# A change to a kernel

A Trainium2 kernel in Tile. Each change is traced through the code before it is run; then its result is given, and at the end why.

## The inputs

From the reference program:

~~~python
kernel_name = 'mk_metaformer_d2_conv_nchw128_0a6681'
~~~

The reference program's inputs, by name, type and shape:

~~~text
x: float32 [2, 128, 64, 64]
L0_conv_b1_offw: float32 [2, 128, 1, 1]
L0_conv_b1_offb: float32 [2]
L0_conv_b1_modw: float32 [1, 128, 1, 1]
L0_conv_b1_modb: float32 [1]
L0_conv_b1_regw: float32 [256, 128, 1, 1]
L0_conv_b1_gng: float32 [256]
L0_conv_b1_gnb: float32 [256]
L0_conv_b2_offw: float32 [2, 128, 1, 1]
L0_conv_b2_offb: float32 [2]
L0_conv_b2_modw: float32 [1, 128, 1, 1]
L0_conv_b2_modb: float32 [1]
L0_conv_b2_regw: float32 [256, 128, 1, 1]
L0_conv_b2_gng: float32 [256]
L0_conv_b2_gnb: float32 [256]
L0_conv_b3_offw: float32 [18, 128, 3, 3]
L0_conv_b3_offb: float32 [18]
L0_conv_b3_modw: float32 [9, 128, 3, 3]
L0_conv_b3_modb: float32 [9]
L0_conv_b3_regw: float32 [256, 128, 3, 3]
L0_conv_b3_gng: float32 [256]
L0_conv_b3_gnb: float32 [256]
L0_conv_b4_offw: float32 [98, 128, 7, 7]
L0_conv_b4_offb: float32 [98]
L0_conv_b4_modw: float32 [49, 128, 7, 7]
L0_conv_b4_modb: float32 [49]
L0_conv_b4_regw: float32 [256, 128, 7, 7]
L0_conv_b4_gng: float32 [256]
L0_conv_b4_gnb: float32 [256]
L0_conv_pool_w: float32 [256, 128, 1, 1]
L0_conv_pool_gng: float32 [256]
L0_conv_pool_gnb: float32 [256]
L0_conv_fuse_w: float32 [128, 1280, 1, 1]
L0_conv_fuse_gng: float32 [128]
L0_conv_fuse_gnb: float32 [128]
L0_ffn_router_w: float32 [128, 8]
L0_ffn_router_b: float32 [8]
L0_ffn_expert_w: float32 [8, 128, 128]
L0_ffn_expert_b: float32 [8, 128]
L1_conv_in_proj_w: float32 [512, 128]
L1_conv_dwconv_w: float32 [512, 1, 5, 5]
L1_conv_conv1d_w: float32 [256, 1, 4]
L1_conv_conv1d_b: float32 [256]
L1_conv_x_proj_w: float32 [40, 256]
L1_conv_dt_proj_w: float32 [256, 8]
L1_conv_dt_proj_b: float32 [256]
L1_conv_A_log: float32 [256, 16]
L1_conv_D: float32 [256]
L1_conv_out_proj_w: float32 [128, 256]
L1_conv_ca_fc1_w: float32 [16, 256]
L1_conv_ca_fc2_w: float32 [256, 16]
L1_conv_sa_conv_w: float32 [1, 2, 7]
L1_ffn_gate_w: float32 [64, 128]
L1_ffn_gate_b: float32 [64]
L1_ffn_weight1: float32 [64, 129, 512]
L1_ffn_weight2: float32 [64, 513, 128]
~~~

## The kernel

This version passes the check below. Parts that the changes do not touch are left out, as marked.

~~~python
import functools
from collections import deque
from contextlib import ExitStack
from itertools import chain
import concourse.bass as bass
import concourse.tile as tile
from concourse import mybir
from concourse._compat import with_exitstack
F32 = mybir.dt.float32
I32 = mybir.dt.int32
AF = mybir.ActivationFunctionType
ALU = mybir.AluOpType
AX = mybir.AxisListType
PSUM = bass.MemoryType.PSUM
ET = mybir.EngineType
DRAM = bass.MemoryType.DRAM
P = 128
B = 2
C = 128
H = W = 64
N = H * W
NT = N // P
GT = 4
OT = 2
# ... lines 25 to 27 left out
NG = NT // GT
BRANCH = [(1, 0), (1, 0), (3, 1), (7, 3)]
TAPS = [(j, ky, kx, p) for j, (k, p) in enumerate(BRANCH) for ky in range(k) for kx in range(k)]
NTAP = len(TAPS)
FIRST = [0, 1, 2, 11]
NO = 3 * NTAP
TW = H + 3
E0 = 8
E1 = 64
HID = 512
DS = 16
LC = 512
# ... lines 40 to 55 left out
class Env:
    def __init__(self, tc, ctx, d):
        self.tc, self.nc, self.d = tc, tc.nc, d
        cp = ctx.enter_context(tc.tile_pool(name="const", bufs=1))
        nc = self.nc
        self.ident = cp.tile([P, P], F32, name="ident")
        nc.sync.dma_start(out=self.ident, in_=d["c_ident"])
        self.gm16 = cp.tile([P, P], F32, name="gm16")
        nc.scalar.dma_start(out=self.gm16, in_=d["c_gm16"])
        self.gm8 = cp.tile([P, P], F32, name="gm8")
        nc.scalar.dma_start(out=self.gm8, in_=d["c_gm8"])
        self.zero = cp.tile([P, 512], F32, name="zero")
        nc.vector.memset(self.zero, 0.0)
# ... lines 69 to 74 left out
def token_norm_gen(env, pool, tag, src, dst, eps):
    nc = env.nc
    st = pool.tile([P, GT, 6], F32, name=tag + "_st", tag=tag + "_st")
    mv = pool.tile([P, GT, 2], F32, name=tag + "_mv", tag=tag + "_mv")
    rs = pool.tile([P, GT], F32, name=tag + "_rs", tag=tag + "_rs")
    for j in range(GT):
        nc.vector.bn_stats(st[:, j, :], src[:, j, :])
        nc.vector.bn_aggr(mv[:, j, :], st[:, j, :])
    yield from rstd_gen(nc, rs, mv[:, :, 1], eps)
    for j in range(GT):
        nc.vector.tensor_scalar(
            dst[:, j, :], src[:, j, :], mv[:, j, 0:1], rs[:, j : j + 1], ALU.subtract, ALU.mult
        )
    yield
def token_norm(*args):
    for _ in token_norm_gen(*args):
        pass
def transpose4(nc, ident, ps, srcs):
    for j, s in enumerate(srcs):
        nc.tensor.transpose(ps[:, j, :], s, ident)
def group_coefs_gen(env, pool, pp, mv, gamma, beta, gm, k, eps, tag):
    nc = env.nc
    new = lambda t: pool.tile([P, k], F32, name=f"{tag}_{t}", tag=f"{tag}_{t}")
    m, v, mg, d, sc, sh = (new(t) for t in ("m", "v", "mg", "d", "sc", "sh"))
# ... lines 99 to 101 left out
    for _ in range(4):
# ... lines 103 to 105 left out
    nc.vector.tensor_tensor(d, d, d, ALU.mult)
    nc.vector.tensor_tensor(d, d, mv[:, :, 1], ALU.add)
    nc.tensor.matmul(ps[:, 1, :], gm, d, start=True, stop=True)
    for _ in range(4):
# ... lines 110 to 113 left out
    nc.vector.tensor_tensor(sc, v, gamma, ALU.mult)
    nc.vector.tensor_tensor(d, mg, sc, ALU.mult)
    nc.vector.tensor_tensor(sh, beta, d, ALU.subtract)
    return sc, sh
class Side:
    def __init__(self):
        self.todo = deque()
    def add(self, *gens):
        self.todo.extend(gens)
    def step(self):
        while self.todo:
            try:
                return next(self.todo[0]) or SMALL
            except StopIteration:
                self.todo.popleft()
        return 0.0
    def drain(self):
        while self.todo:
            self.step()
def mixed(gens, n):
    todo, live = deque(gens), deque()
    while todo or live:
        if todo and len(live) < n:
            live.append(todo.popleft())
        gen = live.popleft()
        try:
            weight = next(gen)
            live.append(gen)
# ... lines 142 to 154 stand in the diff
        self.gn = wp.tile([P, 2, 10], F32, name="gn")
        self.gnf = wp.tile([P, 2], F32, name="gnf")
        self.stats = [wp.tile([P, 8, NG, 6], F32, name=f"stats{b}") for b in range(B)]
        self.xm = [wp.tile([P, 1], F32, name=f"xm{b}") for b in range(B)]
        self.table = [self.dp.tile([TW * TW, 4 * C], F32, name=f"table{b}", tag=f"table{b}") for b in range(B)]
        self.yd = [self.dp.tile([8, P, N], F32, name=f"yd{b}", tag=f"yd{b}") for b in range(B)]
        self.xp = [self.dp.tile([P, H + 6, W + 6], F32, name=f"xp{b}", tag=f"xp{b}") for b in range(B)]
        self.fd = [self.dp.tile([P, N], F32, name=f"fd{b}", tag=f"fd{b}") for b in range(B)]
        dram = lambda name, shape, dt: self.dp.tile(shape, dt, name=name, tag=name)
        self.w4d = {(1, g): dram(f"w4d{g}", [P, GT, NTAP, 4], F32) for g in range(NG)}
        self.idxd = {(1, g): dram(f"idxd{g}", [P, GT, NTAP], I32) for g in range(NG)}
        self.normed = set()
    def open_offsets(self, pool):
        wp = pool("l0a", 1)
        self.wa = wp.tile([P, 5, 10, 147], F32, name="wa")
        self.wb = wp.tile([P, 5, 5, 147], F32, name="wb")
        self.wc = wp.tile([P, 5, 5, NO], F32, name="wc")
        self.obias = wp.tile([P, NO], F32, name="obias")
        self.base = wp.tile([P, 4, NTAP], F32, name="base")
        self.xd = wp.tile([P, 3, XR, XC], F32, name="xd")
        self.yd0 = wp.tile([P, 3, 7, XC], F32, name="yd0")
        self.yd1 = wp.tile([P, 3, 6, XC], F32, name="yd1")
        self.padc = [wp.tile([P, 8, W + 6], F32, name=f"padc{i}") for i in range(2)]
        self.xsum = wp.tile([P, NG], F32, name="xsum")
        self.sp = pool("l0n", 1)
        self.op = pool("l0o", 1)
    def load_weights(self):
# ... lines 182 to 190 left out
        for r, at in ((0, 0), (2, 26)):
# ... lines 192 to 196 left out
        base, row = d["c_base"], OT * 2 * NTAP
        for il in range(4):
            own = self.base[il * 32 : (il + 1) * 32]
            at = base.offset + (il % 2) * 2 * NTAP
            load(own[:, 0:2, :], bass.AP(base.tensor, at, [[0, 32], [W * row, 2], [1, NTAP]]))
            at = base.offset + NTAP
            load(own[:, 2:4, :], bass.AP(base.tensor, at, [[2 * row, 32], [row, 2], [1, NTAP]]))
# ... lines 204 to 226 left out
        self.env.nc.sync.dma_start(out=self.regw[c], in_=self.env.d["regw"][:, c * CH : (c + 1) * CH, :])
    def zero_table(self, b):
        nc, z = self.env.nc, self.env.zero
        flat = self.table[b].rearrange("r e -> (r e)")
        n = TW * 4 * C // P
        for y in (0, TW - 2):
            to = flat[y * P * n : (y + 2) * P * n].rearrange("(t p n) -> p t n", t=2, p=P)
            nc.sync.dma_start(out=to, in_=z[:, :n].unsqueeze(1).to_broadcast([P, 2, n]))
        yield
        to = bass.AP(flat.tensor, flat.offset + (2 * TW - 2) * 4 * C, [[TW * 4 * C, H], [4 * C, 4], [1, 4 * C]])
        nc.sync.dma_start(out=to, in_=z[:H, :].unsqueeze(1).to_broadcast([H, 4, 4 * C]))
        yield
        for y in (0, 3 + H):
            nc.sync.dma_start(
                out=self.xp[b][:, y : y + 3, :], in_=z[:, : 3 * (W + 6)].rearrange("p (y x) -> p y x", y=3)
            )
    def norm(self, b, pp, tag):
        yield from self.zero_table(b)
        yield from mixed([self.norm_group(b, g, self.sp, pp, tag, slack=2) for g in range(NG)], 2)
        yield from self.norm_end(b)
    def norm_group(self, b, g, sp, pp, tag, xc=None, xn=None, slack=0):
        env, nc = self.env, self.env.nc
        tab = self.table[b].rearrange("(y x) e -> y x e", x=TW)
        xp = self.xp[b]
        if xc is None:
            xc = sp.tile([P, 512], F32, name=f"xc{g % 2}")
# ... lines 253 to 255 left out
        pt = pp.tile([P, GT, P], F32, name="nrm_pt", tag=tag)
        transpose4(nc, env.ident, pt, [xc[:, j * P : (j + 1) * P] for j in range(GT)])
        if xn is None:
            xn = sp.tile([P, GT, C], F32, name=f"xn{g % 2}")
        nc.scalar.copy(xn, pt)
        for _ in range(2 + slack):
            yield
        yield from token_norm_gen(env, sp, f"n0{g % 2}" if slack else "n0", xn, xn, 1e-6)
        pb = pp.tile([P, GT, P], F32, name="pad_pt", tag=tag)
        transpose4(nc, env.ident, pb, [xn[:, j, :] for j in range(GT)])
        at = self.padc[g % 2][:, :, 3 : 3 + W]
# ... lines 267 to 277 left out
        for _ in range(2 + slack):
# ... lines 279 to 281 left out
    def norm_end(self, b):
        nc = self.env.nc
        xm = self.xm[b]
# ... lines 285 to 288 left out
    def offset_stream(self, runs, ahead=None):
        nc = self.env.nc
        arith = iter(())
        todo = deque()
        def piece():
            nonlocal arith
            if todo:
                wait, fs = todo[0]
                if wait:
                    todo[0] = wait - 1, fs
# ... lines 299 to 307 left out
        for b, g, dst in runs:
# ... lines 309 to 322 left out
            run = {}
# ... lines 324 to 326 left out
            for fill in FILLS:
                self.p_f.rotate(-1)
                po = self.p_f[0].tile([P, 2, NO], F32, name="po")
# ... lines 330 to 345 left out
        for _ in arith:
# ... lines 347 to 350 left out
        self.env.nc.sync.dma_start(out=stage, in_=self.xp[b][:, y0 : y0 + XR, :])
# ... lines 352 to 378 left out
    def products(self, po, name, wins):
# ... lines 380 to 392 left out
        taps.sort(key=lambda t: -rank(*t[2:]))
        todo = []
# ... lines 395 to 408 left out
    def combine(self, fill, po, run, g, idx, w4, store):
        nc = self.env.nc
        two = lambda ap: ap.unsqueeze(1).to_broadcast([P, 2, NO])
        add = lambda out, x, y: nc.vector.tensor_tensor(out, x, y, ALU.add)
# ... lines 413 to 416 left out
        def new(other):
            run["raw"] = self.op.tile([P, OT, NO], F32, name="raw")
            add(run["raw"], run["to"], two(other))
        def first():
            run["to"] = self.op.tile([P, OT, NO], F32, name="to")
# ... lines 422 to 436 left out
    def corners(self, y0, py, raw, idx, w4, store):
        nc, sp = self.env.nc, self.op
        yxm = sp.tile([P, 3, OT, NTAP], F32, name="yxm")
        for i, (k, _) in enumerate(BRANCH):
# ... lines 441 to 475 left out
        row = sp.tile([P, n], F32, name="row")
# ... lines 477 to 500 left out
    def run(self, build, after):
        env, tc, nc = self.env, self.env.tc, self.env.nc
        pools = lambda ctx: lambda name, bufs, **kw: ctx.enter_context(tc.tile_pool(name=name, bufs=bufs, **kw))
        with ExitStack() as ctx:
# ... lines 505 to 510 left out
            first = ctx.enter_context(ExitStack())
# ... lines 512 to 518 left out
            with (
                tc.tile_pool(name="nrm", bufs=3) as sp,
                tc.tile_pool(name="nrmp", bufs=4, space=PSUM) as pp,
            ):
# ... lines 523 to 528 left out
                xn = self.vp.tile([P, GT, 4 * C], F32, name="v")
# ... lines 530 to 557 left out
            def more():
# ... lines 559 to 561 left out
            conv, rest = Side(), Side()
# ... lines 563 to 575 left out
            conv.drain()
# ... lines 577 to 579 left out
            side = ctx.enter_context(tc.tile_pool(name="l0ps", bufs=2, space=PSUM))
            rest.add(after(0, side))
            cur = self.load_group(1, 0)
            for g in range(NG):
                nxt = self.load_group(1, g + 1) if g + 1 < NG else None
                self.sample(1, g, *cur, conv, rest, 2, lambda: nxt)
# ... lines 586 to 600 left out
    def sample(self, b, g, idx, w4, conv, rest, pace, after):
        env, nc = self.env, self.env.nc
# ... lines 603 to 616 left out
        if not self.held:
            self.held.append(fetch(idx, 0))
        for br, (k, _) in enumerate(BRANCH):
            for t in range(FIRST[br], FIRST[br] + k * k):
# ... lines 621 to 624 left out
                if t + 1 < NTAP:
                    self.held.append(fetch(idx, t + 1))
                elif after():
                    self.held.append(fetch(after()[0], 0))
                v = self.held.popleft()
                v4 = v.rearrange("p j (q c) -> p j q c", q=4)
                w = pw[:, :, tw, :].unsqueeze(3).to_broadcast([P, GT, 4, C])
                nc.vector.tensor_tensor(v4, v4, w, ALU.mult)
# ... lines 633 to 635 left out
                pt = self.p_t.tile([P, GT, P], F32, name="pst")
                transpose4(nc, env.ident, pt, [v4[:, j, 0, :] for j in range(GT)])
                st = self.stp.tile([P, 512], F32, name="st", bufs=3)
                nc.scalar.copy(st, pt.rearrange("p j t -> p (j t)"))
                self.late.append(functools.partial(self.product, b, g, br, t, st))
                if len(self.late) > 2:
                    self.late.popleft()()
# ... lines 643 to 646 left out
                conv.step()
                for _ in range(pace):
                    rest.step()
    def product(self, b, g, br, t, st):
        nc = self.env.nc
        self.made[b] += 1
        first, last = t == FIRST[br], t == FIRST[br] + BRANCH[br][0] ** 2 - 1
        if first:
            self.out = [self.p_o.tile([P, 512], F32, name="out") for _ in range(2)]
        for half in range(2):
            nc.tensor.matmul(
# ... lines 658 to 660 left out
                start=first,
                stop=last,
            )
        c = t // CH
        if t % CH == CH - 1 and not (b == B - 1 and g == NG - 1 and c + 3 >= NCH):
            self.pending.append((4, functools.partial(self.load_chunk, (c + 3) % NCH)))
        if last:
            for half in range(2):
                r = 2 * br + half
                ys = self.stp.tile([P, 512], F32, name="ys", bufs=4)
# ... lines 671 to 679 stand in the diff
        nc.sync.dma_start(out=fw, in_=d["fuse_w"])
        nc.sync.dma_start(out=pw, in_=d["pool_w"])
        mv = fp.tile([P, 10, 2], F32, name="mv")
        while self.made[b] < NG * NTAP or self.pending:
            yield
        for i in range(8):
            nc.vector.bn_aggr(mv[:, i, :], stats[:, i, :, :])
            if i % 4 == 3:
# ... lines 688 to 690 left out
        for half in range(2):
            nc.tensor.matmul(px[:, half : half + 1], pw[:, half * P : (half + 1) * P], xm, start=True, stop=True)
        nc.vector.tensor_copy(mv[:, 8:10, 0], px)
        yield
        coefs = group_coefs_gen(env, fp, pp, mv, self.gn[:, 0, :], self.gn[:, 1, :], env.gm16, 10, 1e-5, "ga")
        sc, sh = yield from coefs
        x5 = fp.tile([P, 2], F32, name="x5")
        nc.vector.tensor_tensor(x5, mv[:, 8:10, 0], sc[:, 8:10], ALU.mult)
        nc.vector.tensor_tensor(x5, x5, sh[:, 8:10], ALU.add)
# ... lines 700 to 704 left out
        fv = fp.tile([P, 1], F32, name="fv")
        nc.vector.tensor_copy(fv, pf)
        yield
        nk = N // cs
        fst = fp.tile([P, nk, 6], F32, name="fst")
        def fetch(g):
            if g < nk:
                ycs[g] = sp.tile([P, 8, cs], F32, name="yc", bufs=2)
                cut = slice(g * cs, (g + 1) * cs)
                nc.sync.dma_start(out=ycs[g], in_=self.yd[b][:, :, cut].rearrange("r p t -> p r t"))
        ycs = {}
        fetch(0)
        for _ in range(3):
            yield
        held = deque()
        for g in range(nk):
            cut = slice(g * cs, (g + 1) * cs)
            yc = ycs.pop(g)
            fetch(g + 1)
            po = ps([P, cs], "pfo")
            for i in range(10):
                if i >= 2:
                    nc.tensor.matmul(po, fw[:, i - 2, :], yc[:, i - 2, :], start=i == 2, stop=i == 9)
                if i < 8:
                    nc.scalar.activation(
# ... lines 730 to 736 stand in the diff
            nc.scalar.activation(fa[:, :cs], po, AF.Identity, bias=fv)
            nc.scalar.dma_start(out=self.fd[b][:, cut], in_=fa[:, :cs])
            held.append(functools.partial(nc.vector.bn_stats, fst[:, g, :], fa[:, :cs]))
        for _ in range(2):
            for _ in range(4):
                yield
            held.popleft()()
        fmv = fp.tile([P, 1, 2], F32, name="fmv")
# ... lines 745 to 771 stand in the diff
        self.eb = wp.tile([E0, C], F32, name="eb")
        self.tri = wp.tile([P, E0, E0], F32, name="tri")
        nc.sync.dma_start(out=self.rw, in_=d["router_w"])
        nc.sync.dma_start(out=self.rb, in_=d["router_b"].partition_broadcast(P))
# ... lines 776 to 810 stand in the diff
        nc.scalar.activation(lg, lg, AF.Exp)
        yield
        yield
        nc.vector.tensor_reduce(s1, lg, AX.X, ALU.add)
        nc.vector.reciprocal(s1, s1)
        nc.vector.tensor_tensor(lg, lg, s1.unsqueeze(2).to_broadcast([P, GT, E0]), ALU.mult)
        mine = lg.unsqueeze(3).to_broadcast(big)
        other = lg.unsqueeze(2).to_broadcast(big)
# ... lines 819 to 823 left out
        nc.vector.tensor_tensor(eq, eq, self.tri.unsqueeze(1).to_broadcast(big), ALU.mult)
        nc.vector.tensor_tensor(gt, gt, eq, ALU.add)
        rank = sp.tile([P, GT, E0], F32, name="rank")
        nc.vector.tensor_reduce(rank, gt, AX.X, ALU.add)
        yield
        gate = sp.tile([P, GT, E0], F32, name="gate")
        nc.vector.scalar_tensor_tensor(gate, rank, 1.5, lg, ALU.is_lt, ALU.mult)
        nc.vector.tensor_reduce(s1, gate, AX.X, ALU.add)
# ... lines 832 to 872 stand in the diff
NPATCH = NI * NJ
NPOS = PH * PW
CG = 64
SMALL = 0.11
TB = 1
AHEAD = 3
BCB = 5
def view(ap, offset, dims):
    return bass.AP(ap.tensor, ap.offset + offset, [list(ap.ap[0])] + [list(x) for x in dims])
def position_matrices(env, pos):
    nc, w = env.nc, env.d["dwconv_w"]
    n = KP * NPOS * CG
    flat = pos.rearrange("o p s c -> o p (s c)")
    for o in range(512 // CG):
        for at in range(0, NPOS * CG, 512):
            nc.sync.dma_start(out=flat[o, :, at : at + 512], in_=env.zero[:KP, :512])
            if at % 1024:
                yield
    for t in range(25):
        dy, dx = divmod(t, 5)
        for o in range(512 // CG):
            to = bass.AP(
                pos.tensor,
                pos.offset + o * n + (dy * (PW + 4) + dx) * NPOS * CG,
                [[((PW + 4) * NPOS + PW) * CG, PH], [(NPOS + 1) * CG, PW], [1, CG]],
            )
            src = w[t : t + 1, o * CG : (o + 1) * CG].unsqueeze(1).to_broadcast([1, PW, CG])
            nc.sync.dma_start(out=to, in_=src.to_broadcast([PH, PW, CG]))
            yield
class L1Conv:
    def __init__(self, env, dp, wp, x2, x3):
# ... lines 904 to 910 stand in the diff
            t = wp.tile(shape, F32, name="w_" + name)
            nc.sync.dma_start(out=t, in_=d[name] if src is None else src)
            return t
        self.c1w = load("conv1d_w", [P, 2, 4])
        self.c1b = load("conv1d_b", [P, 2])
        self.xpw = load("x_proj_w", [P, 2, 40])
        self.dtb = load("dt_proj_b", [P, 2])
        self.A = load("A_log", [P, 2, DS])
# ... lines 919 to 923 left out
        self.sqb = wp.tile([P, len(SQUARES)], F32, name="sqb")
        for i, (_, t, _) in enumerate(SQUARES):
            nc.vector.memset(self.sqb[:, i : i + 1], t)
        nc.scalar.activation(self.A, self.A, AF.Exp)
        nc.vector.tensor_scalar(self.A, self.A, -1.0, None, ALU.mult)
        self.xsd = [self.dp.tile([256, 3 + N], F32, name=f"xsd{b}", tag=f"xsd{b}") for b in range(B)]
        self.zsd = [self.dp.tile([256, N], F32, name=f"zsd{b}", tag=f"zsd{b}") for b in range(B)]
        self.att = [self.dp.tile([2, N + 6], F32, name=f"att{b}", tag=f"att{b}") for b in range(B)]
        self.sad = [self.dp.tile([1, N], F32, name=f"sad{b}", tag=f"sad{b}") for b in range(B)]
        self.w1 = [wp.tile([P, 2, 4], F32, name=f"w1_{b}") for b in range(B)]
        for b in range(B):
            for h in range(2):
                nc.sync.dma_start(out=self.xsd[b][h * P : (h + 1) * P, 0:3], in_=self.env.zero[:, 0:3])
            for s in range(2):
# ... lines 938 to 943 stand in the diff
        held = deque()
        def later(*todo):
            held.append(todo)
            if len(held) > 2:
                for f in held.popleft():
                    f()
        def last():
            while held:
                for f in held.popleft():
                    f()
                yield 0.3
            yield
# ... lines 956 to 968 stand in the diff
            ch = o * CG % yg
            if ch == 0:
                Y = sp.tile([NPATCH, NPOS, yg], F32, name="Y", bufs=1)
            tm = sp.tile([KP, NPOS, CG], F32, name="tm", bufs=TB)
            nc.sync.dma_start(out=tm, in_=self.pos[o])
            X = sp.tile([KP, CG, NPATCH], F32, name="X", bufs=1)
            own = ipw[:, o * CG : (o + 1) * CG]
            for p0 in range(0, NPATCH, 8):
                ps = bank([KP, 8, CG], "ps1")
                for k in range(8):
                    i, j = divmod(p0 + k, NJ)
                    patch = hs[:, j, PH * i : PH * i + PH + 4, :].rearrange("p y x -> p (y x)")
                    nc.tensor.matmul(ps[:, k, :], patch, own, start=True, stop=True)
                later(copy(X[:, :, p0 : p0 + 8], ps.rearrange("p k c -> p c k")))
                yield 0.65
            yield from last()
            for c0 in range(0, CG, 8):
                ps = bank([NPATCH, 8, NPOS], "ps2")
# ... lines 987 to 990 left out
                later(copy(Y[:, :, ch + c0 : ch + c0 + 8], ps.rearrange("p c s -> p s c")))
                yield 0.45
            yield from last()
# ... lines 994 to 996 left out
            for py in range(PH):
                img = sp.tile([yg, NI, W], F32, name="img", tag="io", bufs=3)
                at = (o + 1) * CG % 256 or 256
                ch = slice(at - yg, at)
                dst = self.xsd[b][ch, 3:] if x_half else self.zsd[b][ch, :]
                dst = dst.rearrange("c (i y x) -> c y i x", y=PH, x=W)[:, py, :, :]
                for x0, nx in ((0, 4), (4, 2)):
                    ps = bank([yg, nx, NPATCH], "ps3")
                    for x in range(nx):
                        nc.tensor.transpose(ps[:, x, :], Y[:, py * PW + x0 + x, :], env.ident[:NPATCH, :NPATCH])
                    nj = NJ if x0 + nx <= W - PW * (NJ - 1) else NJ - 1
                    to = view(img, x0, [(W, NI), (PW, nj), (1, nx)])
                    todo = [copy(to, ps.rearrange("p x (i j) -> p i j x", j=NJ)[:, :, 0:nj, :])]
                    if x0:
                        todo.append(functools.partial(nc.sync.dma_start, out=dst, in_=img))
                    later(*todo)
                    if x0 or b == B - 1:
                        yield 0.45
            yield from last()
            if not x_half:
                nc.vector.tensor_reduce(zst[:, 0, (o - 4) * CG // yg, :], Y, AX.X, ALU.add)
                yield
# ... lines 1019 to 1034 stand in the diff
        nc.scalar.copy(
            hs[:, 1:NJ, rows, 0:PW].rearrange("p j y x -> p y j x"),
# ... lines 1037 to 1042 stand in the diff
        nc = self.env.nc
        xs = sp.tile([P, 512], F32, name="xst", tag="io", bufs=3)
        nc.sync.dma_start(out=xs, in_=self.xsd[b][half * P : (half + 1) * P, 3 + g * 512 : 3 + (g + 1) * 512])
        for _ in range(3):
            yield
        nc.vector.tensor_reduce(st[:, half, 0, g : g + 1], xs, AX.X, ALU.add)
        nc.vector.tensor_reduce(st[:, half, 1, g : g + 1], xs, AX.X, ALU.max)
        yield
    def channel_attention(self, b, sp, bank):
        nc = self.env.nc
        st = sp.tile([P, 2, 2, NG], F32, name="st8", bufs=1)
        yield from mixed([self.channel_stats(b, h, g, st, sp) for h in range(2) for g in range(NG)], 2)
        one = lambda shape, name: sp.tile(shape, F32, name=name, bufs=1)
        amp = one([P, 2, 2], "amp")
        for half in range(2):
            nc.vector.tensor_reduce(amp[:, half, 0:1], st[:, half, 0, :], AX.X, ALU.add)
            nc.vector.tensor_reduce(amp[:, half, 1:2], st[:, half, 1, :], AX.X, ALU.max)
            nc.vector.tensor_scalar(amp[:, half, 0:1], amp[:, half, 0:1], 1.0 / N, None, ALU.mult)
        yield
        p1 = bank([16, 2], "p1")
# ... lines 1063 to 1066 left out
        nc.vector.tensor_tensor(r2, r1, p1, ALU.mult)
        yield
        p2 = bank([P, 2, 2], "p2")
# ... lines 1070 to 1074 left out
        nc.vector.tensor_tensor(self.w1[b], self.c1w, ca.unsqueeze(2).to_broadcast([P, 2, 4]), ALU.mult)
        yield
    def position_attention(self, b, zst, sp, bank):
# ... lines 1078 to 1081 left out
        nc.vector.tensor_scalar(zz[:, 0, :], zz[:, 0, :], 1.0 / 256, None, ALU.mult)
        yield
        att = self.att[b]
        last = W - PW * (NJ - 1)
        for s in range(2):
            img = att[s, 3 : 3 + N].rearrange("(i y x) -> i y x", y=PH, x=W)
            for i in range(NI):
                src = zz[NJ * i : NJ * (i + 1), s, :].rearrange("p (y x) -> p y x", x=PW)
                nc.sync.dma_start(
                    out=img[i, :, 0 : W - last].rearrange("y (j x) -> j y x", x=PW), in_=src[0 : NJ - 1, :, :]
                )
                nc.sync.dma_start(out=img[i, :, W - last :].unsqueeze(0), in_=src[NJ - 1 : NJ, :, 0:last])
                if i % 2:
                    yield
        for _ in range(6):
            yield 0.25
        yield from mixed([self.position_weights(b, g, sp, bank) for g in range(NG)], 3)
    def position_weights(self, b, g, sp, bank):
        nc, att = self.env.nc, self.att[b]
        sh = sp.tile([14, 512], F32, name="sh14", tag="io", bufs=3)
        for s in range(2):
            nc.sync.dma_start(
                out=sh[7 * s : 7 * s + 7, :],
                in_=bass.AP(att.tensor, att.offset + s * (N + 6) + g * 512, [[1, 7], [1, 512]]),
# ... lines 1106 to 1108 left out
        pa = bank([1, 512], "pa")
        nc.tensor.matmul(pa, self.saw, sh, start=True, stop=True)
        row = sp.tile([1, 512], F32, name="row", tag="io", bufs=3)
        nc.scalar.activation(row, pa, AF.Sigmoid)
        nc.sync.dma_start(out=self.sad[b][:, g * 512 : (g + 1) * 512], in_=row)
        yield
    def prepare(self, b, k, sp, pp, res):
        env, nc = self.env, self.env.nc
        l0 = k * LC
        bank = lambda shape, name: pp.tile(shape, F32, name=name, tag="m")
        wk = lambda name: sp.tile([P, 2, LC], F32, name=name, tag="wk", bufs=5)
        xc = sp.tile([P, 2, LC + 3], F32, name="xc", bufs=1)
        nc.sync.dma_start(
            out=xc, in_=self.xsd[b].rearrange("(h p) l -> p h l", p=P)[:, :, l0 : l0 + LC + 3]
# ... lines 1123 to 1135 left out
        for h in halves:
            bias = self.c1b[:, h : h + 1]
# ... lines 1138 to 1183 left out
        nc.scalar.activation(e, e, AF.Exp, scale=-1.0)
# ... lines 1185 to 1189 left out
        for i, (sc, _, add) in enumerate(SQUARES):
# ... lines 1191 to 1206 left out
    def scan(self, sp, ps, pp, rest, ahead):
        env, nc = self.env, self.env.nc
# ... lines 1209 to 1214 left out
        NK = N // LC
# ... lines 1216 to 1218 left out
        gen, res = nxt(0)
        for _ in gen:
            pass
        units = [(k, n, half) for k in range(B * NK) for n in range(DS) for half in range(2)]
# ... lines 1223 to 1241 left out
        adds, py = deque(), {}
        def add(k, half, by, what, first, last):
            if first:
                py[k, half] = ps.tile([P, LC], F32, name=f"py{half}", tag=f"py{half}", bufs=1)
# ... lines 1246 to 1253 left out
        side, keep, credit = Side(), None, 0
        for u, (k, n, half) in enumerate(units):
# ... lines 1256 to 1258 left out
            last = n == DS - 2 and half == 0
# ... lines 1260 to 1277 left out
            sc = sp.tile([P, LC], F32, name="sc", bufs=6)
            nc.vector.tensor_tensor(sc, s, bc[:, 1, :], ALU.mult)
            keep = state[:, half, n : n + 1], s[:, LC - 1 : LC]
# ... lines 1281 to 1292 left out
        for _ in project(B * NK - 1):
            pass
    def project(self, b, k, py, ys, sp, pp):
        nc = self.env.nc
        xr = sp.tile([P, GT, C], F32, name="xr", bufs=1)
# ... lines 1298 to 1303 left out
        po = pp.tile([P, GT, P], F32, name="po", tag="m")
# ... lines 1305 to 1319 left out
    def run(self, after, ahead):
        tc = self.env.tc
        with (
            tc.tile_pool(name="scs", bufs=2) as sp,
            tc.tile_pool(name="scp", bufs=2, space=PSUM) as ps,
            tc.tile_pool(name="scm", bufs=3, space=PSUM) as pp,
# ... lines 1326 to 1335 left out
NHC = HID // P
EARLY = 9
LATE = 4
class L1Ffn:
    def __init__(self, env, ctx):
        self.env, self.ctx = env, ctx
        self.early, self.w1 = None, []
# ... lines 1343 to 1346 left out
        self.env.nc.sync.dma_start(out=w1, in_=src)
# ... lines 1348 to 1353 left out
    def run(self, x3, out):
        tc, nc, d = self.env.tc, self.env.nc, self.env.d
        env = self.env
        with ExitStack() as ctx:
            wp = ctx.enter_context(tc.tile_pool(name="f1w", bufs=1))
# ... lines 1359 to 1364 left out
            pq = ctx.enter_context(tc.tile_pool(name="f1q", bufs=1, space=PSUM))
            pd = pq.tile([P, P], F32, name="pd")
            self.gate(x3, G, s1, pd, late)
            hp = ctx.enter_context(tc.tile_pool(name="f1h", bufs=1))
# ... lines 1369 to 1378 left out
            with (
                tc.tile_pool(name="f1o", bufs=3) as sp,
                tc.tile_pool(name="f1op", bufs=4, space=PSUM) as pp,
            ):
                for i, (b, g) in enumerate(work):
# ... lines 1384 to 1386 left out
                    flat = px.rearrange("p j t -> p (j t)")
# ... lines 1388 to 1395 left out
    def gate(self, x3, G, s1, pd, late):
        env, tc, nc, d = self.env, self.env.tc, self.env.nc, self.env.d
        with (
            tc.tile_pool(name="f1r", bufs=1) as rp,
            tc.tile_pool(name="f1s", bufs=2) as sp,
            tc.tile_pool(name="f1p", bufs=2, space=PSUM) as pp,
        ):
            xn = rp.tile([P, NT, B, C], F32, name="xn")
            for g in range(NG):
                for b in range(B):
                    cut = slice(g * GT, (g + 1) * GT)
# ... lines 1407 to 1413 left out
            gb = rp.tile([P, 1], F32, name="gb")
# ... lines 1415 to 1420 left out
            for g in range(NG):
                pl = pp.tile([P, 512], F32, name="pl")
                for b in range(B):
                    dst = xn[:, g * GT : (g + 1) * GT, b, :]
                    token_norm(env, sp, "n3", dst, dst, 1e-5)
                    pb = pp.tile([P, GT, P], F32, name="pb")
                    transpose4(nc, env.ident, pb, [dst[:, j, :] for j in range(GT)])
                    xnt = sp.tile([P, 512], F32, name="xnt")
# ... lines 1429 to 1445 left out
            for g in range(NG):
                cut = slice(g * 512, (g + 1) * 512)
                nc.vector.tensor_tensor(G[:, cut], lg[:, cut], G[:, cut], ALU.subtract)
                nc.scalar.mul(G[:, cut], G[:, cut], total)
                pt = pp.tile([P, GT, P], F32, name="pgt", tag="pb")
# ... lines 1451 to 1463 left out
            for b in range(B):
                own = slice(b * E1, (b + 1) * E1)
                nc.vector.tensor_copy(rows[own, :], pw[own, b, :])
            nc.tensor.transpose(pd, rows, env.ident)
    def experts(self, hp, pd, ob, w2b, late, then):
        env, tc, nc, d = self.env, self.env.tc, self.env.nc, self.env.d
        K = E1 // EQ
        R = P // EQ
        own = hp.tile([P, E1, P], F32, name="own")
        for q in range(K):
            (nc.vector if q % 2 else nc.gpsimd).memset(own[:, q * EQ : (q + 1) * EQ, :], 0.0)
        w1b = hp.tile([P, K, HID], F32, name="w1b")
        for q in range(K):
            nc.scalar.dma_start(
                out=w1b[:, q, :],
                in_=d["weight1"][q * EQ : (q + 1) * EQ, C, :].unsqueeze(1).to_broadcast([EQ, R, HID]),
            )
        pick = hp.tile([P, K, NHC, P], F32, name="pick")
        nc.gpsimd.memset(pick, 0.0)
        for q in range(K):
            for c in range(NHC):
                to = view(pick, (q * NHC + c) * P + q * EQ, [(E1, B), (1, EQ)])
                nc.gpsimd.tensor_copy(to, view(env.ident, c * B, [(1, B), (R, EQ)]))
        for q in range(K):
            for b in range(B):
                to = view(own, q * EQ * P + b, [(P + R, EQ)])
                nc.vector.tensor_copy(to, pd[:, b * E1 + q * EQ : b * E1 + (q + 1) * EQ])
        with (
            tc.tile_pool(name="f1b", bufs=2) as bp,
            tc.tile_pool(name="f1hp", bufs=2, space=PSUM) as pp,
            tc.tile_pool(name="f1op1", bufs=1, space=PSUM) as po,
        ):
# ... lines 1496 to 1503 left out
            for q in range(K):
# ... lines 1505 to 1510 left out
                hs = bp.tile([P, HID], F32, name="hs")
                nc.vector.tensor_tensor(hs, ph, w1b[:, q, :], ALU.add)
                nc.scalar.activation(hs, hs, AF.Gelu)
                pt = pp.tile([P, NHC, P], F32, name="pt")
                for c in range(NHC):
                    nc.tensor.transpose(pt[:, c, :], view(hs, c, [(NHC, P)]), env.ident)
                to = view(own, q * EQ * P, [(P + R, EQ), (B, NHC), (1, B)])
                nc.vector.tensor_copy(to, view(pt, 0, [(R, EQ), (P, NHC), (1, B)]))
# ... lines 1519 to 1521 left out
            pa = po.tile([P, P], F32, name="pa")
            for q in range(K):
# ... lines 1524 to 1534 left out
                nc.scalar.copy(os, ph)
                for c in range(NHC):
                    nc.tensor.matmul(
                        pa, pick[:, q, c, :], os[:, c, :], start=q == 0 and c == 0, stop=q == K - 1 and c == NHC - 1
                    )
            for b in range(B):
                nc.vector.memset(ob[b], 0.0)
                mine = slice(b * E1, (b + 1) * E1)
                nc.vector.tensor_tensor(ob[b][mine, :], pa[mine, :], w2b[mine, :], ALU.add)
@with_exitstack
def metaformer_kernel(ctx: ExitStack, tc: tile.TileContext, d: dict, out: bass.AP):
# ... lines 1546 to 1552 stand in the diff
    with tc.manual_schedule(engines={ET.PE, ET.DVE, ET.Activation, ET.Pool, ET.SP}), ExitStack() as l0:
# ... lines 1554 to 1567 stand in the diff
def _layout(i):
    import numpy as np
    a = {k: np.asarray(v) for k, v in i.items()}
    d = {"x": a["x"].reshape(B, C, N)}
    wmat, bias = [], []
    for j, (k, _) in enumerate(BRANCH):
        ow, ob = a[f"L0_conv_b{j + 1}_offw"], a[f"L0_conv_b{j + 1}_offb"]
        w = np.concatenate([ow[0::2], ow[1::2], a[f"L0_conv_b{j + 1}_modw"]], 0)
        wmat.append(w.transpose(1, 2, 3, 0))
        bias += [ob[0::2], ob[1::2], a[f"L0_conv_b{j + 1}_modb"]]
# ... lines 1578 to 1581 left out
    d["obias"] = np.concatenate(bias)
# ... lines 1583 to 1595 left out
    d["expert_w"] = a["L0_ffn_expert_w"].transpose(1, 0, 2).reshape(C, E0 * C)
    d["expert_b"] = a["L0_ffn_expert_b"].reshape(1, E0 * C)
# ... lines 1598 to 1618 left out
        same = part[:, None] // n == part[None, :] // n
        d[f"c_gm{n}"] = same.astype(np.float32) / n
    base = np.empty((P, OT, 2, NTAP), np.float32)
    for t, (_, ky, kx, pad) in enumerate(TAPS):
        base[:, :, 0, t] = 2 * np.arange(OT)[None, :] + (part // W)[:, None] + ky - pad
        base[:, :, 1, t] = (part % W)[:, None] + kx - pad
    d["c_base"] = base.reshape(P, OT, 2 * NTAP)
    d["c_tri"] = np.tril(np.ones((E0, E0), np.float32), -1)
    return {k: np.ascontiguousarray(v) for k, v in d.items()}
def kernel(**inputs):
# ... lines 1629 to 1638 left out
    out = nc.dram_tensor("out_dram", (B, C, N), F32, kind="ExternalOutput").ap()
# ... lines 1640 to 1642 left out
    return r.results[0]["out_dram"].reshape(B, C, H, W)
~~~

## The check

Each version is built for the chip and then run in the instruction-level simulator with its race detector on. The run must end, and the outputs must be finite and agree with the reference within bounds. A version can fail by a data race, a semaphore race, a deadlock, NaN or inf, wrong values, a read of memory that it has not written, or a refusal by the build. The simulator fills memory that was never written with NaN and refuses most reads of bytes that still belong to an earlier tile. Tile gives a tile its slot at its first write; tiles of one tag take their slots in the order in which the code first writes them, while other ready work may be reordered; a deadlock over slots is found when the kernel is built.

## Change 1, to the kernel above

~~~diff
--- before.py
+++ after.py
@@ -142,13 +142,29 @@
             yield weight
         except StopIteration:
             pass
+def paced(gens, every, steps, units):
+    todo, live, since = deque(gens), deque(), every
+    while todo or live:
+        if todo and (since >= every or not live):
+            live.append([todo.popleft(), 0])
+            since = 0
+        run = min(live, key=lambda r: r[1])
+        n = len(live)
+        try:
+            next(run[0])
+            run[1] += 1
+            if run is live[-1]:
+                since += 1
+            yield units / n
+        except StopIteration:
+            live.remove(run)
 def together(gens, n):
     for _ in mixed(gens, n):
         pass
 class L0Conv:
-    def __init__(self, env, ctx, x1):
+    def __init__(self, env, ctx):
         tc, nc, d = env.tc, env.nc, env.d
-        self.env, self.x1 = env, x1
+        self.env = env
         pool = lambda name, bufs, **kw: ctx.enter_context(tc.tile_pool(name=name, bufs=bufs, **kw))
         wp = pool("l0w", 1)
         self.dp = pool("l0d", 1, space=DRAM)
@@ -671,9 +687,9 @@
                 nc.scalar.copy(ys, self.out[half])
                 nc.scalar.dma_start(out=self.yd[b][r, :, g * 512 : (g + 1) * 512], in_=ys)
                 self.pending.append((4, functools.partial(nc.vector.bn_stats, self.stats[b][:, r, g, :], ys)))
-    def finish(self, b, fp, sp, pp, cs):
+    def finish(self, b, cp, fp, sp, pp, cs):
         env, nc, d = self.env, self.env.nc, self.env.d
-        x1, stats, xm = self.x1[b], self.stats[b], self.xm[b]
+        stats, xm = self.stats[b], self.xm[b]
         ps = lambda shape, name: pp.tile(shape, F32, name=name, tag="m")
         fw = fp.tile([P, 10, C], F32, name="fw")
         pw = fp.tile([P, 256], F32, name="pwl")
@@ -730,7 +746,7 @@
                         yc[:, i, :], yc[:, i, :], AF.Relu, bias=sh[:, i : i + 1], scale=sc[:, i : i + 1]
                     )
                 if i % 2:
-                    yield 0.38
+                    yield 0.75
                 if i == 7 and len(held) > 1:
                     held.popleft()()
             fa = sp.tile([P, 512], F32, name="fa", bufs=3)
@@ -745,27 +761,28 @@
         nc.vector.bn_aggr(fmv[:, 0, :], fst)
         coefs = group_coefs_gen(env, fp, pp, fmv, self.gnf[:, 0:1], self.gnf[:, 1:2], env.gm8, 1, 1e-5, "gf")
         sc, sh = yield from coefs
-        def residual(g):
-            cut = slice(g * 512, (g + 1) * 512)
-            xc = sp.tile([P, 512], F32, name="xr", bufs=2)
-            nc.sync.dma_start(out=xc, in_=d["x"][b, :, cut])
-            fa = sp.tile([P, 512], F32, name="fa", bufs=3)
-            nc.sync.dma_start(out=fa, in_=self.fd[b][:, cut])
-            for _ in range(3):
-                yield
-            nc.scalar.activation(fa, fa, AF.Relu, bias=sh, scale=sc)
-            yield
-            yield
-            for py in range(2):
-                nat = view(xc, py * W, [(2 * W, 4), (2, 32), (1, 2)])
-                nc.vector.tensor_tensor(nat, view(fa, py * 256, [(32, 4), (1, 32), (P, 2)]), nat, ALU.add)
-            nc.sync.dma_start(out=x1[:, cut], in_=xc)
-            yield
-        yield from mixed([residual(g) for g in range(NG)], 2)
+        keep = cp.tile([P, 2], F32, name="keep")
+        nc.vector.tensor_copy(keep[:, 0:1], sc)
+        nc.vector.tensor_copy(keep[:, 1:2], sh)
+        return keep
+    def residual(self, b, g, keep, xc, sp):
+        nc, cut = self.env.nc, slice(g * 512, (g + 1) * 512)
+        nc.sync.dma_start(out=xc, in_=self.env.d["x"][b, :, cut])
+        fa = sp.tile([P, 512], F32, name="fa", tag="t", bufs=4)
+        nc.sync.dma_start(out=fa, in_=self.fd[b][:, cut])
+        for _ in range(3):
+            yield
+        nc.scalar.activation(fa, fa, AF.Relu, bias=keep[:, 1:2], scale=keep[:, 0:1])
+        yield
+        yield
+        for py in range(2):
+            nat = view(xc, py * W, [(2 * W, 4), (2, 32), (1, 2)])
+            nc.vector.tensor_tensor(nat, view(fa, py * 256, [(32, 4), (1, 32), (P, 2)]), nat, ALU.add)
+        yield
 class L0Ffn:
     def __init__(self, env, dp, wp, gp):
         nc, d = env.nc, env.d
-        self.env, self.dp, self.gp = env, dp, gp
+        self.env, self.dp, self.gp, self.used = env, dp, gp, 0
         self.rw = wp.tile([P, E0], F32, name="rw")
         self.rb = wp.tile([P, E0], F32, name="rb")
         self.ew = wp.tile([P, E0 * C], F32, name="ew")
@@ -776,35 +793,44 @@
         nc.sync.dma_start(out=self.ew, in_=d["expert_w"])
         nc.sync.dma_start(out=self.eb, in_=d["expert_b"].rearrange("o (e c) -> (o e) c", c=C))
         nc.sync.dma_start(out=self.tri, in_=d["c_tri"].partition_broadcast(P))
-    def group(self, b, g, x1, x2, sp, pp):
+    def take(self):
+        while self.used > 1:
+            yield
+        self.used += 1
+    def give(self):
+        self.used -= 1
+    def group(self, b, g, residual, norm, x2, sp, pp):
         env, nc = self.env, self.env.nc
         bank = lambda shape, name: pp.tile(shape, F32, name=name, tag="m")
-        more = 2 if b == B - 1 else 0
-        xt = sp.tile([P, GT, C], F32, name="xt")
-        xc = sp.tile([P, GT, P], F32, name="xc")
-        nc.sync.dma_start(out=xc.rearrange("p j t -> p (j t)"), in_=x1[:, g * 512 : (g + 1) * 512])
-        yield
-        yield
+        row = lambda name: sp.tile([P, GT, C], F32, name=name, tag="t", bufs=4)
+        xc = sp.tile([P, 512], F32, name="xc", bufs=4)
+        yield from residual(b, g, xc, sp)
+        yield from self.take()
         pt = bank([P, GT, P], "pt")
-        transpose4(nc, env.ident, pt, [xc[:, j, :] for j in range(GT)])
+        transpose4(nc, env.ident, pt, [xc[:, j * P : (j + 1) * P] for j in range(GT)])
+        yield
+        xt = row("xt")
         nc.scalar.copy(xt, pt)
-        for _ in range(2 + more):
-            yield
-        xn = sp.tile([P, GT, C], F32, name="xn")
-        yield from token_norm_gen(env, sp, "n1", xt, xn, 1e-5)
+        self.give()
+        yield
+        yield from token_norm_gen(env, sp, "n1", xt, xt, 1e-5)
+        yield from self.take()
         pb = bank([P, GT, P], "pb")
-        transpose4(nc, env.ident, pb, [xn[:, j, :] for j in range(GT)])
+        transpose4(nc, env.ident, pb, [xt[:, j, :] for j in range(GT)])
+        yield
         xnt = sp.tile([P, GT, P], F32, name="xnt")
         nc.scalar.copy(xnt, pb)
-        yield
+        self.give()
+        yield
+        yield from self.take()
         pl = bank([P, GT, E0], "pl")
         for j in range(GT):
             nc.tensor.matmul(pl[:, j, :], xnt[:, j, :], self.rw, start=True, stop=True)
-        for _ in range(2 + more):
-            yield
+        yield
         big = [P, GT, E0, E0]
         lg = sp.tile([P, GT, E0], F32, name="lg")
         nc.vector.tensor_tensor(lg, pl, self.rb.unsqueeze(1).to_broadcast([P, GT, E0]), ALU.add)
+        self.give()
         s1 = sp.tile([P, GT], F32, name="s1")
         nc.vector.tensor_reduce(s1, lg, AX.X, ALU.max)
         nc.vector.tensor_tensor(lg, lg, s1.unsqueeze(2).to_broadcast([P, GT, E0]), ALU.subtract)
@@ -832,41 +858,56 @@
         nc.vector.reciprocal(s1, s1)
         nc.vector.tensor_tensor(gate, gate, s1.unsqueeze(2).to_broadcast([P, GT, E0]), ALU.mult)
         yield
+        yield from self.take()
         pg = bank([E0, GT, P], "pg")
         for j in range(GT):
             nc.tensor.transpose(pg[:, j, :], gate[:, j, :], env.ident)
-        gtr = sp.tile([E0, GT, P], F32, name="gtr")
-        nc.scalar.copy(gtr, pg)
+        yield
+        gtr = sp.tile([E0, 512], F32, name="gtr")
+        nc.scalar.copy(gtr, pg.rearrange("e j t -> e (j t)"))
+        self.give()
         gd = self.dp.tile([E0, 512], F32, name=f"gd{b}_{g}", tag=f"gd{b}_{g}")
-        nc.scalar.dma_start(out=gd, in_=gtr.rearrange("e j t -> e (j t)"))
+        nc.scalar.dma_start(out=gd, in_=gtr)
+        for _ in range(2):
+            yield
         gb = sp.tile([P, E0, 512], F32, name="gb")
         nc.sync.dma_start(out=gb, in_=gd.partition_broadcast(P))
-        for _ in range(3 + 4 * more):
-            yield 0.2
-        flat = xnt.rearrange("p j t -> p (j t)").unsqueeze(1)
+        for _ in range(3):
+            yield
+        flat = xnt.rearrange("p j t -> p (j t)")
         h = E0 - self.gp
-        if self.gp:
-            nc.gpsimd.tensor_tensor(gb[:, h:, :], gb[:, h:, :], flat.to_broadcast([P, E0 - h, 512]), ALU.mult)
         for e in range(0, h, 2):
-            nc.vector.tensor_tensor(
-                gb[:, e : e + 2, :], gb[:, e : e + 2, :], flat.to_broadcast([P, 2, 512]), ALU.mult
-            )
-            yield
-        po = bank([P, GT, C], "po")
-        for j in range(GT):
-            cut = slice(j * P, (j + 1) * P)
-            for e in range(E0):
-                nc.tensor.matmul(
-                    po[:, j, :], gb[:, e, cut], self.ew[:, e * C : (e + 1) * C], start=e == 0, stop=False
-                )
-            nc.tensor.matmul(po[:, j, :], gtr[:, j, :], self.eb, start=False, stop=True)
-            if j % 2:
+            if self.gp:
+                for i in range(e, e + 2):
+                    nc.gpsimd.tensor_tensor(gb[:, h + i, :], gb[:, h + i, :], flat, ALU.mult)
+                    nc.vector.tensor_tensor(gb[:, i, :], gb[:, i, :], flat, ALU.mult)
+                    yield
+            else:
+                two = flat.unsqueeze(1).to_broadcast([P, 2, 512])
+                nc.vector.tensor_tensor(gb[:, e : e + 2, :], gb[:, e : e + 2, :], two, ALU.mult)
                 yield
-        for _ in range(1 + 2 * more):
-            yield
-        nc.vector.tensor_tensor(xt, xt, po, ALU.add)
-        nc.sync.dma_start(out=x2[:, g * GT : (g + 1) * GT, :], in_=xt)
-        yield
+        yield from self.take()
+        po = bank([P, 512], "po")
+        for e in range(E0):
+            nc.tensor.matmul(po, self.ew[:, e * C : (e + 1) * C], gb[:, e, :], start=e == 0, stop=False)
+            if e == E0 // 2:
+                yield
+        nc.tensor.matmul(po, self.eb, gtr, start=False, stop=True)
+        yield
+        yield
+        nc.vector.tensor_tensor(xc, xc, po, ALU.add)
+        self.give()
+        yield
+        yield from self.take()
+        pq = bank([P, GT, P], "pq")
+        transpose4(nc, env.ident, pq, [xc[:, j * P : (j + 1) * P] for j in range(GT)])
+        yield
+        xo = row("xo")
+        nc.scalar.copy(xo, pq)
+        self.give()
+        nc.sync.dma_start(out=x2[:, g * GT : (g + 1) * GT, :], in_=xo)
+        yield
+        yield from norm(b, xo, row("hn"), g, sp, bank, self)
 PH, PW = 8, 6
 KP = (PH + 4) * (PW + 4)
 NI, NJ = H // PH, (W + PW - 1) // PW
@@ -904,7 +945,7 @@
         nc, d = env.nc, env.d
         self.env, self.dp, self.x2, self.x3 = env, dp, x2, x3
         self.pos = dp.tile([512 // CG, KP, NPOS, CG], F32, name="pos")
-        self.wp = wp
+        self.wp, self.hs = wp, {}
     def constants(self):
         nc, d, wp = self.env.nc, self.env.d, self.wp
         def load(name, shape, src=None):
@@ -938,6 +979,13 @@
                 nc.sync.dma_start(out=self.att[b][s : s + 1, 0:3], in_=self.env.zero[0:1, 0:3])
                 nc.sync.dma_start(out=self.att[b][s : s + 1, N + 3 :], in_=self.env.zero[0:1, 0:3])
             yield
+    def borders(self, b, hp):
+        hs = self.hs[b] = hp.tile([P, NJ, H + 4, PW + 4], F32, name="hs")
+        for j in range(NJ):
+            self.env.nc.vector.memset(hs[:, j, :, :], 0.0)
+            if j % 4 == 3:
+                yield
+        yield
     def convs(self, b, sp, pp):
         env, nc, d = self.env, self.env.nc, self.env.d
         bank = lambda shape, name: pp.tile(shape, F32, name=name, tag="m")
@@ -956,13 +1004,8 @@
         copy = lambda out, in_: functools.partial(nc.scalar.copy, out, in_)
         ipw = sp.tile([P, 512], F32, name="ipw", bufs=1)
         nc.sync.dma_start(out=ipw, in_=d["in_proj_w"])
-        hs = sp.tile([P, NJ, H + 4, PW + 4], F32, name="hs", bufs=1)
-        for j in range(NJ):
-            nc.vector.memset(hs[:, j, :, :], 0.0)
-            if j % 4 == 3:
-                yield
-        yield
-        yield from mixed([self.norm(b, g, hs, sp, bank) for g in range(NG)], 2)
+        hs = self.hs[b]
+        yield
         yg = CG if b == 0 else 2 * CG
         zst = sp.tile([NPATCH, 2, 256 // yg, NPOS], F32, name="zst", bufs=1)
         for o in range(512 // CG):
@@ -1019,16 +1062,12 @@
                 nc.vector.tensor_reduce(zst[:, 1, (o - 4) * CG // yg, :], Y, AX.X, ALU.max)
             yield
         yield from mixed([self.position_attention(b, zst, sp, bank), self.channel_attention(b, sp, bank)], 2)
-    def norm(self, b, g, hs, sp, bank):
-        env, nc = self.env, self.env.nc
-        hn = sp.tile([P, GT, C], F32, name="hn", tag="io", bufs=3)
-        nc.sync.dma_start(out=hn, in_=self.x2[b][:, g * GT : (g + 1) * GT, :])
-        yield
-        yield
-        yield from token_norm_gen(env, sp, "n2", hn, hn, 1e-6)
+    def norm(self, b, x, hn, g, sp, bank, banks):
+        env, nc, hs = self.env, self.env.nc, self.hs[b]
+        yield from token_norm_gen(env, sp, "n2", x, hn, 1e-6)
+        yield from banks.take()
         pb = bank([P, GT, P], "pb")
         transpose4(nc, env.ident, pb, [hn[:, j, :] for j in range(GT)])
-        yield
         yield
         pb = pb.rearrange("p j (y x) -> p (j y) x", x=W)
         rows = slice(2 + 8 * g, 10 + 8 * g)
@@ -1037,6 +1076,7 @@
             pb[:, :, 4:W].rearrange("p y (j x) -> p y j x", x=PW),
         )
         nc.scalar.copy(hs[:, 0, rows, 2:PW], pb[:, :, 0:4])
+        banks.give()
         nc.scalar.copy(hs[:, 0 : NJ - 1, rows, PW : PW + 4], hs[:, 1:NJ, rows, 0:4])
         yield
     def channel_stats(self, b, half, g, st, sp):
@@ -1546,7 +1586,6 @@
     env = Env(tc, ctx, d)
     dp = ctx.enter_context(tc.tile_pool(name="x", bufs=1, space=DRAM))
     tile_d = lambda shape, name: [dp.tile(shape, F32, name=f"{name}{b}", tag=f"{name}{b}") for b in range(B)]
-    x1 = tile_d([P, N], "x1_")
     x2, x3 = tile_d([P, NT, C], "x2_"), tile_d([P, NT, C], "x3_")
     keep = ctx.enter_context(tc.tile_pool(name="keep", bufs=1))
     last = L1Ffn(env, ctx)
@@ -1554,14 +1593,18 @@
         mixer = L1Conv(env, dp, keep, x2, x3)
         def after(b, pp):
             first = b == 0
-            with tc.tile_pool(name=f"fin{b}", bufs=1) as sp:
-                yield from conv.finish(b, sp, sp, pp, 256)
-            with tc.tile_pool(name=f"f0w{b}", bufs=1) as wp, tc.tile_pool(name=f"f0s{b}", bufs=2) as sp:
-                ffn = L0Ffn(env, dp, wp, 0 if first else E0 // 2)
-                yield from mixed([ffn.group(b, g, x1[b], x2[b], sp, pp) for g in range(NG)], 2)
-            with tc.tile_pool(name=f"cv{b}", bufs=2) as sp:
-                yield from mixer.convs(b, sp, pp)
-        conv = L0Conv(env, l0, x1)
+            with tc.tile_pool(name=f"hp{b}", bufs=1) as hp:
+                with tc.tile_pool(name=f"fin{b}", bufs=1) as sp:
+                    keep = yield from conv.finish(b, hp, sp, sp, pp, 512)
+                yield from mixer.borders(b, hp)
+                residual = lambda b, g, xc, sp: conv.residual(b, g, keep, xc, sp)
+                with tc.tile_pool(name=f"f0w{b}", bufs=1) as wp, tc.tile_pool(name=f"f0s{b}", bufs=2) as sp:
+                    ffn = L0Ffn(env, dp, wp, 0 if first else E0 // 2)
+                    groups = [ffn.group(b, g, residual, mixer.norm, x2[b], sp, pp) for g in range(NG)]
+                    yield from paced(groups, 12, 44, 0.5)
+                with tc.tile_pool(name=f"cv{b}", bufs=2) as sp:
+                    yield from mixer.convs(b, sp, pp)
+        conv = L0Conv(env, l0)
         conv.run(chain(mixer.constants(), position_matrices(env, mixer.pos)), after)
         mixer.run(functools.partial(after, 1), last.ahead)
     last.run(x3, out)
~~~

### Trace

1. The hunks, in order.
   - `paced` is new. It admits generators by `every`, steps the one chosen by `min`, and never uses `steps`.
   - `L0Conv` loses `x1`. `finish` gains `cp` and is called with `cs` 512 instead of 256, so `yc` is [P,8,512].
   - The residual leaves `finish`. `keep` [P,2] in pool `hp` carries the coefficients, and `residual` becomes a method with `fa` under tag "t", 4 bufs.
   - `L0Ffn.take`/`give` count PSUM banks of tag "m", at most 2.
   - `group` is rewritten: `xc` has 4 bufs, `xt`, `xo` and `hn` share tag "t", `po` is transposed to channel-major, then come `pq` and `norm`.
   - `hs` moves to pool `hp` through `borders`. `norm` takes its input in SBUF.
   - `after` nests the pools and calls `paced(groups, 12, 44, 0.5)`. The DRAM tile `x1_` is removed.

2. `keep` and `finish`. `nc.vector.tensor_copy(keep[:, 0:1], sc)` and the copy of `sh` write both columns before `return keep`. `residual` reads `keep[:, 1:2]` as bias and `keep[:, 0:1]` as scale, as the old `sh` and `sc`. Pool `hp` encloses every reader, so closing `fin` does not take it away. This closes.

3. `finish` at `cs` 512: `nk` = 4096/512 = 8, `po` is [128,512] F32 = 2048 bytes, exactly one bank, which the Trainium skill's PSUM page gives as the limit of one matmul output. `fa[:, :cs]` is the whole tile. `yc` grows from 8 to 16 KiB a slot, two slots. The total of SBUF at that point cannot be formed from the printed lines.

4. The new product. `po` receives `matmul(po, ew_e, gb[:, e, :])`: lhsT is [in, out] and rhs [in, token], so `po` is [out channel, 512 tokens]. The bias term uses `self.eb` [8,128] with `gtr` [8,512], contraction 8. `start` is on e = 0 only, `stop` on the bias matmul: one group in one bank. `xc`, the residual in [channel, token], is added, and `pq` turns it back to [token, channel] for `x2`. Layout agrees. GpSimd's `tensor_tensor` touches only `gb` and `xnt`, both SBUF, so no PSUM operand arises there.

5. `hs` borders. `borders` clears all NJ = 11 blocks before any group exists, and `norm` writes interior rows from `pb`. `hs` is 11*68*10*4 = 29,920 bytes per partition, moved from the `cv` pool to `hp`; during the FFN phase it is now added. The FFN tiles themselves are about 60 KiB, comparable with the `X`, `Y` and `tm` it used to sit beside. No refusal is shown.

6. `paced` by hand. There are NG = 32/4 = 8 groups, `every` = 12, `since` starts at 12.
   - Trip 1: `since >= every`, so `[g0, 0]` is appended and `since` = 0. `min` gives g0, which is also `live[-1]`; its count and `since` become 1.
   - Trips 2 to 12: only g0 is live; at the end g0 has 12 and `since` = 12.
   - Trip 13: g1 is appended with 0. `run = min(live, key=lambda r: r[1])` compares 12 with 0 and takes g1. g0 does not advance.
   - Trips 13 to 24: g1 alone runs to 12, and `since` is 12 again.
   - Trip 25 appends g2, trip 37 g3, trip 49 g4.
   
   So the choice by least count starves older groups: all eight are admitted, each to 12 steps, before g0 makes its 13th step. The argument that might have limited the number live, `steps` = 44, is read nowhere.

7. Does a group reach the end of its `xc` within 12 steps? `residual` yields 3 + 2 + 1 = 6, then one after `pt`, one after `xt`, at least one in `token_norm_gen`, and one each after `pb`, `xnt` and `pl`. That is already 12 yields without counting `rstd_gen`, whose lines are left out and can only add. After these come Exp, rank, gate, `pg`, the five waits around `gb`, four product yields and `po`, before `nc.vector.tensor_tensor(xc, xc, po, ALU.add)` and the `pq` transposes that read `xc`. So at 12 steps every live group still has these accesses of `xc` ahead of it. Any spin in `take` spends steps and only makes this later.

8. Slots of `xc`. `xc = sp.tile([P, 512], F32, name="xc", bufs=4)` has four. g0 to g3 write theirs with `nc.sync.dma_start(out=xc, ...)` in their first step. At trip 49 g4 does the same and needs a fifth slot. The slot that comes free first is g0's, released after g0's `pq` transposes, which are written in the code only after all eight groups have had 12 steps.

9. Can other ready work run ahead and free it? The block is under `tc.manual_schedule` for PE, DVE, Activation, Pool and SP. g4's DMA sits on the SP queue, and g0's later `nc.sync.dma_start(out=gb, ...)` follows it there; without `gb` there is no `po`, no add, no `pq`. Even with the queue order set aside, tag "m" binds: first writes under one tag follow code order. With g4's `pt` written before g0's `pq` in the code, `pq` of g0 waits behind `pt` of g4, which transposes `xc` of g4, which waits for `pq` of g0. The cycle stands on both counts.

10. Tag "t" gives a second instance. After four groups, `xt` of g0 to g3 can hold all four slots until their later `pb` transposes, while `fa` of g4 wants one. This lies just behind the `xc` write. `take` limits only PSUM banks and does nothing for SBUF slots.

11. Weighing. The layout change, coefficients and borders hold. The scheduling helper admits eight groups against four `xc` slots, in fixed Python order independent of timing, and already for b = 0. The cycle precedes any run, so values and races are not reached. The expected result is a slot deadlock found at the build, at the fifth group's `xc`.

Verdict before the run: it deadlocks (chance of passing: 4 in 100).

### Result

The version deadlocked.

~~~text
DeadlockException: Deadlock detected!
Tile xc_19899 (needed by I-19900, InstDMACopy from kernel.py::770) is waiting for a slot of tag 'xc' (without tag= or offset=, a tile's tag is its name) of pool 'f0s0' (bufs=4); all of that tag's slots are held by xc_19159, xc_19348, xc_19557, xc_19732.
Tile v_20117 (needed by I-20120, InstDMACopy from kernel.py::611) is waiting for a slot of tag 'v' (without tag= or offset=, a tile's tag is its name) of pool 'l0v' (bufs=6); all of that tag's slots are held by v_19958, v_19985, v_20010, v_20035, v_20066, v_20091.
If the tiles on a line above must be live at the same time, raise bufs= for their tag or give some of them another tag.
  line 1683, in kernel: with _tile.TileContext(nc) as tc:
~~~

## Trying a fix

Steps 6 and 8 found it: I-19900 is the fifth group's load, xc_19899 its tile, and xc_19159, xc_19348, xc_19557, xc_19732 fill bufs=4. The v_20117 line is likely a consequence through the stalled queues. The repair belongs in `paced`, whose turns must keep groups staggered.

~~~diff
--- before.py
+++ after.py
@@ -144,7 +144,7 @@
             pass
 def paced(gens, every, steps, units):
-    todo, live, since = deque(gens), deque(), every
+    todo, live, since, turn = deque(gens), deque(), every, 0
     while todo or live:
-        if todo and (since >= every or not live):
+        if todo and (not live or (since >= every and len(live) * every < steps)):
             live.append([todo.popleft(), 0])
             since = 0
@@ -153,5 +153,6 @@
         try:
             next(run[0])
-            run[1] += 1
+            turn += 1
+            run[1] = turn
             if run is live[-1]:
                 since += 1
~~~

`min` now picks the group served longest ago, so all advance in turn, and `len(live) * every < steps` admits at most four with 12 and 44. That covers `xc`. Twelve-step spacing should leave about three tiles of tag "t" live, and two of `xnt`. The yields in the left-out `rstd_gen` and the turns spent in `take` could shift this. The SBUF total for b = 1 and the changed interleaving in the scan remain risks, but the slot counts look designed for this spacing. Chance of passing: 85 in 100.

The patched version deadlocked.

~~~text
DeadlockException: Deadlock detected!
Tile ys_19583 (needed by I-19584, InstTensorCopy from kernel.py::688) is waiting for a slot of tag 'ys' (without tag= or offset=, a tile's tag is its name) of pool 'l0s' (bufs=4); all of that tag's slots are held by ys_19499, ys_19502, ys_19540, ys_19543.
Tile out_19619 (needed by I-19621, InstMatmult from kernel.py::674) is waiting for a slot of tag 'out' (without tag= or offset=, a tile's tag is its name) of pool 'l0py' (bufs=2); all of that tag's slots are held by out_19579, out_19580.
Tile v_19796 (needed by I-19799, InstDMACopy from kernel.py::612) is waiting for a slot of tag 'v' (without tag= or offset=, a tile's tag is its name) of pool 'l0v' (bufs=6); all of that tag's slots are held by v_19596, v_19641, v_19674, v_19706, v_19740, v_19769.
[cut]
~~~

### A second try, on top of the first

The `xc` fault is gone; another that it hid, and for which the first patch fell short, now shows. I-19584 needs a fifth `ys`; ys_19499, ys_19502, ys_19540 and ys_19543 wait for `bn_stats` calls deferred by `self.pending` with 4. ScalarE stops there, so VectorE must reach those calls without needing a later ScalarE result. `sample` takes two side steps a tap (`pace` 2), so the window is likely four. `finish` waits `range(4)`, but `group` has one `yield` between `nc.scalar.copy(xt, pt)` and `bn_stats`. With one or two groups live `paced` makes that one or two steps. out_19619 and v_19796 likely follow; the message is cut after them. The repair must hold four steps between one group's turns: fixed lanes, empty ones yielding too. The fault is in `paced`; `mixed` is unchanged.

~~~diff
--- before.py
+++ after.py
@@ -144,20 +144,18 @@
             pass
 def paced(gens, every, steps, units):
-    todo, live, since, turn = deque(gens), deque(), every, 0
-    while todo or live:
-        if todo and (not live or (since >= every and len(live) * every < steps)):
-            live.append([todo.popleft(), 0])
-            since = 0
-        run = min(live, key=lambda r: r[1])
-        n = len(live)
-        try:
-            next(run[0])
-            turn += 1
-            run[1] = turn
-            if run is live[-1]:
-                since += 1
-            yield units / n
-        except StopIteration:
-            live.remove(run)
+    lanes = -(-steps // every)
+    todo, live, since = deque(gens), [None] * lanes, every
+    while todo or any(live):
+        for i in range(lanes):
+            if todo and live[i] is None and since >= every:
+                live[i] = todo.popleft()
+                since = 0
+            if live[i] is not None:
+                try:
+                    next(live[i])
+                except StopIteration:
+                    live[i] = None
+            yield units / lanes
+        since += 1
 def together(gens, n):
     for _ in mixed(gens, n):
~~~

The lane count is 44 / 12 rounded up, four, so at most four groups hold `xc`, and each group's consecutive turns lie exactly four yields apart, whether other lanes are full or empty. A round still weighs `units`. Empty turns add side steps, so more of the b = 0 work may be left for a likely drain. The exact `pending` countdown, the yields of `rstd_gen` and the b = 1 space total stay unseen. Chance of passing: 77 in 100.

The patched version passed the check.

The run confirms the lanes: no slot cycle remains and the outputs agree; the patched version was not run on a chip. The patch cures the fault for the check. Empty lanes give up steps to no group. "must hold four steps" is too strong: the first failing version stepped one group back to back, and its message names no `ys`. For the same reason "another that it hid" is not shown: the new turns of the first patch may have brought the `ys` cycle in. The window of four was guessed from left-out lines, and no run tested the empty turns alone.

## Why change 1 failed

When all slots of a tag are held, a request may be written before the release that it waits for only if nothing on the way to that release waits, by data, slots or queue order, for the request. This follows from the order of first writes within a tag and from the in-order queues under `tc.manual_schedule`. Before the change `mixed(..., 2)` kept two groups live and rotated them.

The message after the first try points to another case of this rule. A ScalarE write may wait for a slot whose release on VectorE is written later, but only if no VectorE instruction ahead of that release needs, directly or through another engine, a ScalarE result issued after the blocked write. The order in which side steps fall between the two therefore counts, not only the number of groups. Which side instruction closed that cycle is not shown; the close steps of a lone or paired group are the likely source.

On a chip. The build stops while the instructions are being ordered, so no program exists and nothing reaches a chip.

The trace in hindsight. Steps 6 to 9 decided the first fault: least-count choice, four slots, release written after the fifth request.

Step 10 is not decided by the printed lines: "until their later `pb` transposes". By step 7's count those transposes are issued in step 10, after 9 yields and those of `rstd_gen`, so inside the first 12 unless `rstd_gen`, left out, yields at least three times or `take` spends steps; a group held in the `take` before `pt` has not written its `xt` at all. The message does not name tag "t", which settles nothing, since the DMA into `fa` of g4 is written behind the blocked DMA into its `xc` on the same queue.

Step 7's count of 12 holds on recount. The space doubt of steps 3 and 5 is settled: the patched version keeps those tiles and builds. The trace stopped at the slots of the groups and did not ask how their steps interleave with the sampling work and its `ys` tiles; the run after the first try showed that this mattered.

To carry over. When a new helper interleaves generators that each take a slot early and release it late, run its choice rule by hand and compare the most generators it can have live with the tag's `bufs`; an argument meant as the limit must actually be read. Then check how the new order of steps falls between the deferred releases of the stream it is woven into.
